# A change to a kernel

A Trainium2 kernel in raw Bass. Each change is traced through the code before it is run; then its result is given, and at the end why.

## The inputs

The reference program's inputs, by name, type and shape:

~~~text
x: float32 [4, 1024, 256]
ctx_768: float32 [4, 64, 192]
L0_xattn_Wq: float32 [256, 256]
L0_xattn_bq: float32 [256]
L0_xattn_Wk: float32 [192, 256]
L0_xattn_bk: float32 [256]
L0_xattn_Wv: float32 [192, 256]
L0_xattn_bv: float32 [256]
L0_xattn_Wo: float32 [256, 256]
L0_xattn_bo: float32 [256]
L0_ffn_gate_w: float32 [8, 256]
L0_ffn_sh_gate: float32 [512, 256]
L0_ffn_sh_up: float32 [512, 256]
L0_ffn_sh_down: float32 [256, 512]
L0_ffn_eg: float32 [8, 512, 256]
L0_ffn_eu: float32 [8, 512, 256]
L0_ffn_ed: float32 [8, 256, 512]
~~~

## The kernel

This version passes the check below. Parts that the changes do not touch are left out, as marked.

~~~python
from contextlib import ExitStack
import concourse.bass as bass
from concourse import mybir
ALU = mybir.AluOpType
ACT = mybir.ActivationFunctionType
AX = mybir.AxisListType
F32 = mybir.dt.float32
F16 = mybir.dt.float16
I32 = mybir.dt.int32
P = 128
RSQRT_LINKS = 12
MAGIC = 1597463007.0
def build(nc, x, ctx_t, wq, bq, wk, bk, wv, bv, wo, bo, gate_t, w_all, out):
    B, N, C = x.shape
    CK, BK = ctx_t.shape
    KV = BK // B
    E = w_all.shape[0] // 3 - 1
    HD = 16
    D = C // HD
    HF = C // P
    HH = HD // HF
    F = w_all.shape[2] // HF
    FC = F // P
    T = B * N
    NT = T // P
    GT = 4
    GC = GT * P
    NG = NT // GT
# ... lines 29 to 46 left out
    RT = 4
    XB = 4
    NBUF = 6
    OW = 2 * D + 2
    RP = P // RT
    x_tiles = x.rearrange("b n c -> (b n) c").rearrange("(t p) c -> p t c", p=P)
    out_tiles = out[0:T, :].rearrange("(t p) c -> p t c", p=P)
    with ExitStack() as ctx:
        def sb(name, shape, dt):
            return ctx.enter_context(nc.sbuf_tensor(name, shape, dt))
        def sem(name):
            return ctx.enter_context(nc.semaphore(name))
        bank = [ctx.enter_context(nc.psum_tensor(f"bank{i}", [P, 512], F32)) for i in range(8)]
        x_sb = sb("x_sb", [P, NT, C], F32)
        qx = sb("qx", [P, 2, HF, T], F16)
# ... lines 62 to 90 left out
        ident = sb("ident", [P, P], F16)
        gate_hl = sb("gate_hl", [P, HF, 2, E], F16)
        gate_f = sb("gate_f", [P, HF, E], F32)
        used = [0]
        def carve(shape, dt, parts=P):
            n = 1
            for s in shape:
                n *= s
            cols = n * (2 if dt in (F32, I32) else 1)
            a = arena[0:parts, used[0]:used[0] + cols]
            used[0] += (cols + 15) // 16 * 16
            assert used[0] <= E * 3 * 2 * 1024
            if dt != F16:
                a = a.bitcast(dt)
            if len(shape) == 1:
                return a
            names = "abcde"[:len(shape)]
            return a.rearrange(f"p ({' '.join(names)}) -> p {' '.join(names)}",
                               **{k: v for k, v in zip(names, shape)})
        loads_from = used[0]
        ctx_a = carve([BK], F32)
        ctx_b = carve([BK], F32, CK - P)
        ctx2_a = carve([B, 2, KV], F32)
        ctx2_b = carve([B, 2, KV], F32, CK - P)
        wk_a = carve([C], F32)
        wk_b = carve([C], F32, CK - P)
        wv_a = carve([C], F32)
        wv_b = carve([C], F32, CK - P)
        wq_f = carve([HF, C], F32)
        wo_f = carve([HF, C], F32)
        loads_to = used[0]
        wq_hl = carve([2, HF, C], F16)
        wo_hl = carve([2, HF, C], F16)
        bq_c = carve([HF], F32)
        bk_c = carve([HF], F32)
        bv_r = carve([C], F32, 1)
        bo_r = carve([C], F32, 1)
        ones_r = carve([P], F32, 1)
        ones_f = carve([P], F32)
        bo_bc = carve([C], F32)
        k_f = carve([HF, BK], F32)
        k_h = carve([HF, BK], F16)
        k_l = carve([HF, BK], F16)
        head_mask = carve([HH], F16)
        k_blk = carve([2, B, HF, HH, KV], F16)
        v_blk_h = carve([B, HD // 2, OW], F16)
        v_blk_l = carve([B, HD // 2, 2 * D], F16)
# ... lines 138 to 158 stand in the diff
        xn = carve([2, GT, C], F32)
# ... lines 160 to 170 stand in the diff
        p_l = carve([2, 4, 512], F16)
        r_sum = carve([UT, HD], F32)
        o_f = carve([2, UT, C], F32)
        o_t = carve([2, UT, 2, HF, P], F16)
        used[0] = loads_from
        o_hl = carve([2, UT, 2, C], F16)
        assert used[0] <= loads_to
        used[0] = shared_from
        x2 = carve([2, GT, C], F32)
        x2_hl = carve([XB, GT, 2, C], F16)
        route = [carve([E * NT], F32) for _ in range(7)]
        pick_et = carve([E, NT], F16)
# ... lines 183 to 186 left out
        used[0] = 12 * 2048
# ... lines 188 to 190 left out
        m1 = sb("m1", [P, NT], F32)
        m2 = sb("m2", [P, NT], F32)
        rk = sb("rk", [P, NT], F32)
        w1 = sb("w1", [P, NT], F32)
        w2 = sb("w2", [P, NT], F32)
# ... lines 196 to 200 left out
        big_end = sb("big_end", [P, E], F32)
        big_e = sb("big_e", [P, E], F32)
        small_e = sb("small_e", [P, E], F32)
        small_end = sb("small_end", [P, E], F32)
        limit_e = sb("limit_e", [P, E], F32)
# ... lines 206 to 211 stand in the diff
        h_h = h_hl[:, :, 0]
        h_l = h_hl[:, :, 1]
        r_a, r_b, pick1, pick2 = [a.rearrange("p (t e) -> p t e", e=E) for a in route[0:4]]
# ... lines 215 to 222 stand in the diff
        bo_ready = sem("bo_ready")
# ... lines 224 to 234 stand in the diff
        xnl_ready = sem("xnl_ready")
        xt_ready = sem("xt_ready")
        xt_copied = sem("xt_copied")
        q_ready = sem("q_ready")
        qf_ready = sem("qf_ready")
        qh_ready = sem("qh_ready")
        ql_ready = sem("ql_ready")
        bo_added = sem("bo_added")
# ... lines 243 to 245 left out
        mt_ready = sem("mt_ready")
        mt_copied = sem("mt_copied")
# ... lines 248 to 300 left out
        sp_y = sem("sp_y")
        sp_w = sem("sp_w")
        sp_w_mul = sem("sp_w_mul")
        wt_ready = sem("wt_ready")
        wt_stored = sem("wt_stored")
# ... lines 306 to 324 stand in the diff
        NK = len(steps)
        first_step = [steps.index((n, 0)) for n in range(NSL)]
        last_step = [first_step[n] + (1 if big[n] else 0) for n in range(NSL)]
        def buffers(n):
            q = rank_of[n] % 2
# ... lines 330 to 344 left out
        def splits_of(k):
            lo, hi = SPLITS.get(k, (0, 0))
            return range(lo, hi)
        def weights_split(eng):
            for r in range(4):
                eng.wait_ge(w_lo[r], (3 * (E + 1) + 3 - r) // 4)
        def known(u, lag):
            return 0 <= u - lag < NU
        def rsqrt(dve, link, var, ve, bit, t, y):
            link(dve.tensor_scalar(ve, var, EPS, None, ALU.add))
            link(dve.tensor_scalar(bit, ve.bitcast(I32), 1, None, ALU.logical_shift_right))
            link(dve.tensor_scalar(y.bitcast(I32), bit, -1.0, MAGIC, ALU.mult, ALU.add))
            for _ in range(3):
                link(dve.scalar_tensor_tensor(out=t, in0=y, scalar=-0.5, in1=y, op0=ALU.mult, op1=ALU.mult))
                link(dve.tensor_tensor(t, t, ve, ALU.mult))
# ... lines 360 to 389 stand in the diff
                sp.dma_start(w_stage[:, q % 4, :], w_all[q]).then_inc(w_loaded[q % 4], 16)
            for q in range(4):
                load_w(q)
            rows_t = rows_d.rearrange("(t p) c -> p t c", p=P)
            for v in range(NU):
                sp.wait_ge(ol_ready, v + 1)
                if v >= 2:
                    sp.wait_ge(y_ready, v - 1)
                for t in range(UT):
                    sp.dma_start_transpose(o_t[:, v % 2, t].rearrange("p s h q -> p (s h) q"),
# ... lines 400 to 403 left out
            def transpose_x2(g):
                sp.wait_ge(x2l_ready, g + 1)
# ... lines 406 to 419 left out
            for q in range(NG + 5, 3 * (E + 1)):
                load_w(q)
                if q == 17:
                    sp.wait_ge(wt_ready, 1)
                    sp.dma_start(rows_t[:, :, C:RW], r_b).then_inc(wt_stored, 16)
            sp.wait_ge(place_ready, 1)
            for n in range(NSL):
                for r in buffers(n):
                    sp.wait_ge(x_got[r], 16 * (uses(n) + 1))
# ... lines 429 to 434 left out
        def _(pool):
# ... lines 436 to 440 left out
            pool.memset(ones_f, 1.0).then_inc(const_ready, 1)
            pool.memset(v_blk_h, 0.0).then_inc(const_ready, 1)
            pool.memset(v_blk_l, 0.0).then_inc(const_ready, 1)
            pool.iota(rank[:, :], pattern=[[-1, E]], base=E, channel_multiplier=0,
                      allow_small_or_imprecise_dtypes=True).then_inc(const_ready, 1)
            pool.memset(tri[:, :], 1.0).then_inc(const_ready, 1)
            pool.memset(ones_h[:, :], 1.0).then_inc(const_ready, 1)
            pool.iota(tile_step[:, :], pattern=[[P, NT + 1]], base=0, channel_multiplier=0,
                      allow_small_or_imprecise_dtypes=True).then_inc(const_ready, 1)
            pool.iota(slot_no[:, 0:NBIG], pattern=[[2, NBIG]], base=0, channel_multiplier=0,
                      allow_small_or_imprecise_dtypes=True).then_inc(const_ready, 1)
            pool.iota(slot_no[:, NBIG:NSL], pattern=[[1, NSM]], base=0, channel_multiplier=0,
                      allow_small_or_imprecise_dtypes=True).then_inc(const_ready, 1)
            pool.iota(lane_iota[:, :], pattern=[[1, P]], base=0, channel_multiplier=0,
                      allow_small_or_imprecise_dtypes=True).then_inc(const_ready, 1)
            pool.iota(slot_iota[:, :], pattern=[[1, NS]], base=0, channel_multiplier=0,
                      allow_small_or_imprecise_dtypes=True).then_inc(const_ready, 1)
            pool.iota(pick_no[:, :], pattern=[[1, PICKS]], base=1, channel_multiplier=0,
                      allow_small_or_imprecise_dtypes=True).then_inc(const_ready, 1)
            pool.iota(lane_no[:, :], pattern=[[0, 1]], base=0, channel_multiplier=1,
                      allow_small_or_imprecise_dtypes=True).then_inc(const_ready, 1)
            pool.iota(dump_row[:, :], pattern=[[0, 1]], base=P + T, channel_multiplier=1,
                      allow_small_or_imprecise_dtypes=True).then_inc(const_ready, 1)
            pool.wait_ge(const_ready, 19)
            pool.affine_select(out=tri[:, :], in_=tri[:, :], compare_op=ALU.is_gt, fill=0.0, base=0,
                               pattern=[[1, P]], channel_multiplier=-1).then_inc(const_ready, 1)
            pool.affine_select(out=ident[:, :], in_=ident[:, :], compare_op=ALU.not_equal, fill=1.0, base=0,
                               pattern=[[-1, P]], channel_multiplier=1).then_inc(const_ready, 1)
            pool.affine_select(out=head_mask, in_=head_mask, compare_op=ALU.is_ge, fill=0.0, base=0,
                               pattern=[[-D, HH]], channel_multiplier=1).then_inc(const_ready, 1)
            pool.wait_ge(const_ready, 22)
            pool.affine_select(out=head_mask, in_=head_mask, compare_op=ALU.is_ge, fill=0.0, base=D - 1,
                               pattern=[[D, HH]], channel_multiplier=-1).then_inc(const_ready, 1)
            for r in range(RT):
                rows = neg_ind[r * RP:(r + 1) * RP]
                pool.wait_ge(const_ready, N_CONST - 6 + r)
                pool.affine_select(out=rows, in_=rows, compare_op=ALU.not_equal, fill=-1.0, base=-2 * r,
                                   pattern=[[-HH, HF], [-1, 2], [0, KV]],
                                   channel_multiplier=1).then_inc(const_ready, 1)
# ... lines 480 to 501 stand in the diff
                        v = u - 2
                        pool.wait_ge(oh_ready, v + 1)
                        if v >= 2:
                            pool.wait_ge(ot_got[v % 2], 16 * UT * (v // 2))
                        pool.tensor_tensor(o_hl[:, v % 2, :, 1], o_f[:, v % 2], o_hl[:, v % 2, :, 0],
                                           ALU.subtract).then_inc(ol_ready, 1)
                    if known(u, 0):
                        k = RT * u + r
# ... lines 510 to 512 left out
                        pool.tensor_tensor(p_l[:, u % 2, r], p_f[:, r], p_h[:, u % 2, r],
                                           ALU.subtract).then_inc(pl_ready, 1)
# ... lines 515 to 523 left out
            def scatter(n):
                pool.wait_ge(sp_y, n + 1)
                if n == 0:
                    pool.wait_ge(out_stored, 16 * (NG + 1))
# ... lines 528 to 530 left out
                for r, i in zip(buffers(n), columns(n)):
                    pool.indirect_dma_start(
                        out=out, out_offset=bass.IndirectOffsetOnAxis(ap=map_i[:, 1, i:i + 1], axis=0),
                        in_=y_sb[:, r], in_offset=None, compute_op=ALU.add).then_inc(y_out[r], 16)
            def store_out(g):
                pool.wait_ge(ffn_added, g + 1)
                pool.dma_start(out_tiles[:, g * GT:(g + 1) * GT, :],
                               x_sb[:, g * GT:(g + 1) * GT, :]).then_inc(out_stored, 16)
            AHEAD = 3
            for q in range(1, 3 * (E + 1), 2):
                w = w_sh[:, q] if q < 3 else w_qs[:, q - 3]
                pool.wait_ge(w_hi, q + 1)
                pool.tensor_tensor(w[:, 1], w_stage[:, q % 4, :], w[:, 0], ALU.subtract).then_inc(w_lo[q % 4], 1)
                if q == 21:
                    for g in range(NGB - 1):
                        store_out(g)
                    pool.dma_start(out[T:T + P, :], x_sb[:, 0, :]).then_inc(out_stored, 16)
                    pool.wait_ge(place_ready, 1)
                    pool.wait_ge(wt_stored, 16)
                    for r in range(XB):
                        pool.wait_ge(x2_stored[r], 16 * (NG // XB))
# ... lines 552 to 554 left out
            for g in range(NGB - 1, NG):
                store_out(g)
            for n in range(NSL):
                if n + AHEAD < NSL:
                    gather(n + AHEAD)
                if n >= 2:
                    scatter(n - 2)
            for n in range(NSL - 2, NSL):
# ... lines 563 to 607 stand in the diff
                act.wait_ge(w_loaded[q % 4], 16 * (q // 4 + 1))
                act.copy(w[:, 0], w_stage[:, q % 4, :]).then_inc(w_hi, 1)
            def exps(u, r):
                k = RT * u + r
# ... lines 612 to 614 left out
                act.activation(p_f[:, r], bank[r][:, :], ACT.Exp, scale=exp_scale).then_inc(exp_ready, 1)
            def cast_p(u, r):
                k = RT * u + r
# ... lines 618 to 620 left out
                act.copy(p_h[:, u % 2, r], p_f[:, r]).then_inc(ph_ready, 1)
            def unit(u):
# ... lines 623 to 627 left out
                if known(u, 2):
# ... lines 629 to 632 left out
                    act.copy(o_hl[:, v % 2, :, 0], o_f[:, v % 2]).then_inc(oh_ready, 1)
# ... lines 634 to 642 left out
            def norm2(g):
                if g >= 2:
                    act.wait_ge(x2l_ready, g - 1)
                for i in range(GT):
                    t = GT * g + i
                    ins = act.activation(x2[:, g % 2, i], x_sb[:, t, :], ACT.Identity,
                                         scale=rstd2[:, t:t + 1], bias=shift2[:, t:t + 1])
# ... lines 650 to 655 left out
            def shared_step(k):
# ... lines 657 to 674 left out
                act.copy(h_h[:, hc % 2], h_f[:, hc % 2]).then_inc(hh_ready, 1)
# ... lines 676 to 680 left out
            def slot_step(k):
# ... lines 682 to 686 left out
                if k >= 1 and not is_big(k - 1):
# ... lines 688 to 691 left out
                    act.copy(ht[:, m % 2], bank[4][:, :].bitcast(F16).rearrange(
                        "p (s f t) -> p s f t", s=2, f=FC)).then_inc(sp_ht_copied, 1)
                if k < NK:
# ... lines 695 to 697 left out
                    act.copy(h_sp[:, k % 3, 0], h_f[:, k % 2]).then_inc(sp_hh, 1)
            for k in range(NK + 1):
                slot_step(k)
        @block.vector
        def _(dve):
            links = [0]
            def link(ins):
# ... lines 705 to 776 stand in the diff
            dve.tensor_scalar(exp_scale, flag[:, 1:2], SCALE, None, ALU.mult).then_inc(scale_ready, 1)
            def clip(u, r):
                if known(u, 0):
                    dve.wait_ge(st_scored, RT * u + r + 1)
                    dve.tensor_scalar(bank[r][:, :], bank[r][:, :], CLIP, -CLIP, ALU.min,
                                      ALU.max).then_inc(st_clipped, 1)
            def normalise(v):
                dve.wait_ge(pv_ready, v + 1)
                for t in range(UT):
                    ins = dve.reciprocal(r_sum[:, t].rearrange("p (j h) -> p j h", h=2),
                                         bank[4 + t][:, 0:HD // 2 * OW].rearrange(
                                             "p (j w) -> p j w", w=OW)[:, :, 2 * D:OW])
# ... lines 789 to 792 left out
                for t in range(UT):
                    ins = dve.tensor_tensor(
# ... lines 795 to 806 left out
            def residual(v):
                dve.wait_ge(y_ready, v + 1)
                if v == 0:
                    dve.wait_ge(bo_added, NG)
                xu = x_sb[:, bass.ts(v, UT), :]
                dve.tensor_tensor(xu, xu, bank[6][:, :].rearrange("p (t c) -> p t c", t=UT),
                                  ALU.add).then_inc(y_added, 1)
# ... lines 814 to 1020 left out
            def add_shared(n):
                dve.wait_ge(down_used, FC * (n + 1))
                for i in range(GT // 2):
                    xt = x_sb[:, GT * n + 2 * i:GT * n + 2 * i + 2, :]
                    ins = dve.tensor_tensor(xt, xt, bank[4 + i][:, :].rearrange("p (t c) -> p t c", t=2), ALU.add)
# ... lines 1026 to 1031 left out
            def lane_weights(n):
# ... lines 1033 to 1037 left out
                dve.tensor_tensor(pick_w[:, r[0]:r[-1] + 1], held,
                                  slot_1h[:, at:at + 1, :].to_broadcast([P, len(r), E]), ALU.mult).then_inc(sp_w_mul, 1)
                dve.wait_ge(sp_w_mul, n + 1)
                dve.tensor_reduce(lane_w[:, r[0]:r[-1] + 1], pick_w[:, r[0]:r[-1] + 1], AX.X,
                                  ALU.add).then_inc(sp_w, 1)
            def slot_step(k):
                if k < NK:
# ... lines 1045 to 1047 left out
                    dve.tensor_tensor(h_f[:, k % 2], bank[2 + k % 2][:, :], act_g[:, k % 2],
                                      ALU.mult).then_inc(sp_h, 1)
                if k >= 2 and last_step[steps[k - 2][0]] == k - 2:
# ... lines 1051 to 1060 left out
                    for t, a in enumerate(r):
                        ins = dve.tensor_scalar(y_sb[:, a], bank[5 + n % 3][:, bass.ts(t, C)],
                                                lane_w[:, a:a + 1], None, ALU.mult)
                    ins.then_inc(sp_y, 1)
                if k < NK:
                    dve.wait_ge(sp_hh, k + 1)
                    dve.tensor_tensor(h_sp[:, k % 3, 1], h_f[:, k % 2], h_sp[:, k % 3, 0],
                                      ALU.subtract).then_inc(sp_hl, 1)
                if k < NK and steps[k][1] == 0:
                    lane_weights(steps[k][0])
            for k in range(NK + 2):
                slot_step(k)
        @block.tensor
# ... lines 1074 to 1147 stand in the diff
                if u > 0:
                    pe.wait_ge(exp_ready, RT * u)
                for hf in range(HF):
                    for i, (a, c) in enumerate(THREE):
                        for r in range(RT):
                            rows = slice(r * RP, (r + 1) * RP)
                            ins = mm(bank[r][:, bass.ts(hf, UC)],
                                     k_blk[rows, a, u // UB, hf, 2 * r:2 * r + 2, :].rearrange("p h k -> p (h k)"),
                                     qx[rows, c, hf, bass.ts(u, UC)], hf == 0 and i == 0, False)
                            if hf == HF - 1 and i == 2:
                                ins.then_inc(st_scored, 1)
            def subtract_max(u, r):
                pe.wait_ge(st_clipped, RT * u + r + 1)
                rows = slice(r * RP, (r + 1) * RP)
                for hf in range(HF):
                    ins = mm(bank[r][:, bass.ts(hf, UC)], neg_ind[rows, hf].rearrange("p a k -> p (a k)"),
                             m_t[rows, bass.ts(u, UC)], False, True)
                ins.then_inc(st_ready, 1)
            def weigh(u):
# ... lines 1167 to 1169 left out
                for r in range(RT):
                    pe.wait_ge(pl_ready, RT * u + r + 1)
# ... lines 1172 to 1221 left out
            def count():
# ... lines 1223 to 1382 left out
~~~

## The check

Each version is built for the chip and then run in the instruction-level simulator with its race detector on. The run must end, and the outputs must be finite and agree with the reference within bounds. A version can fail by a data race, a semaphore race, a deadlock, NaN or inf, wrong values, a read of memory that it has not written, or a refusal by the build. The simulator fills memory that was never written with NaN and refuses most reads of bytes that still belong to an earlier tile.

## Change 1, to the kernel above

~~~diff
--- before.py
+++ after.py
@@ -138,21 +138,16 @@
         neg_ind = carve([HF, 2, KV], F16)
         m_t = carve([T], F16)
         stats = carve([2, GT, 6], F32)
-        mean_var = carve([2, GT, 2], F32)
+        stats1 = carve([NT, 6], F32)
         mv2 = carve([NT, 2], F32)
         ve2 = carve([NT], F32)
         bits2 = carve([NT], I32)
         t2 = carve([NT], F32)
         rstd2 = carve([NT], F32)
         shift2 = carve([NT], F32)
-        var_eps = carve([2, GT], F32)
-        rstd = carve([2, GT], F32)
-        bits = carve([2, GT], I32)
-        newton = carve([2, GT], F32)
         q_sum = carve([NG * HF + HF], F32)
         flag = carve([4], F32)
         exp_scale = carve([1], F32)
-        carrier = carve([1], F32)
         m_raw = carve([2, GT, HD], F32)
         m_cl = carve([2, GT, RT, RP], F16)
         shared_from = used[0]
@@ -160,11 +155,7 @@
         xn_h = carve([2, GT, C], F16)
         xn_l = carve([2, GT, C], F16)
         xn_t = carve([2, 2, HF, GC], F16)
-        q_from = used[0]
         q_f = carve([2, HF, GC], F32)
-        used[0] = q_from
-        v_f = carve([B, C], F32)
-        v_hh = carve([B, C], F16)
         used[0] = shared_from
         p_f = carve([4, 512], F32)
         p_h = carve([2, 4, 512], F16)
@@ -206,6 +197,8 @@
         jump_e = sb("jump_e", [P, E], F32)
         pos_f = sb("pos_f", [P, TOP, NT], F32)
         hidden = sb("hidden", [P, 6 * GC], F32)
+        v_f = hidden[:, 0:B * C].rearrange("p (b c) -> p b c", b=B)
+        v_hh = hidden[:, B * C:B * C + B * C // 2].bitcast(F16).rearrange("p (b c) -> p b c", b=B)
         act_g = hidden[:, 0:2 * GC].rearrange("p (r n) -> p r n", r=2)
         h_f = hidden[:, 2 * GC:4 * GC].rearrange("p (r n) -> p r n", r=2)
         h_hl = hidden[:, 4 * GC:6 * GC].bitcast(F16).rearrange("p (r s n) -> p r s n", r=2, s=2)
@@ -215,8 +208,10 @@
         run_et, pos_et = [a.rearrange("p (e t) -> p e t", e=E) for a in route[4:6]]
         one_et = route[6]
         const_ready = sem("const_ready")
-        kv_loaded = sem("kv_loaded")
-        x_loaded = [sem("x_loaded0"), sem("x_loaded1")]
+        k_loaded = sem("k_loaded")
+        q_loaded = sem("q_loaded")
+        v_loaded = sem("v_loaded")
+        x_loaded = [sem(f"x_loaded{g}") for g in range(NG)]
         w_loaded = [sem(f"w_loaded{i}") for i in range(4)]
         k_ready = sem("k_ready")
         v_ready = sem("v_ready")
@@ -224,11 +219,16 @@
         k_copied = sem("k_copied")
         v_copied = sem("v_copied")
         bo_copied = sem("bo_copied")
+        wq_hi = sem("wq_hi")
+        xn_dve = sem("xn_dve")
+        wq_lo = sem("wq_lo")
         proj_split = sem("proj_split")
+        kh_ready = sem("kh_ready")
+        klo_ready = sem("klo_ready")
+        moments_ready = sem("moments_ready")
         kblk_ready = sem("kblk_ready")
         vblk_ready = sem("vblk_ready")
         dve_link = sem("dve_link")
-        ln1_link = sem("ln1_link")
         ln2_link = sem("ln2_link")
         xn_ready = sem("xn_ready")
         xnh_ready = sem("xnh_ready")
@@ -306,19 +306,13 @@
         block = ctx.enter_context(nc.Block())
         LAST_LAG = 4
         N_CONST = 29
-        N_KV = 17
-        def batches(eng, body):
-            body(0)
-            with eng.Fori(1, B) as b:
-                body(b)
+        N_K, N_Q, N_V = 5, 3, 9
+        AHEAD_XN = 1
+        SCORES_WITH = {2: (0,), 3: (1,), 4: (2,), 5: (3,), 6: (4,), 7: (5, 6), 8: (7,)}
+        DVE_TILES = {n: (GT - 1,) if n >= 3 else () for n in range(NG)}
         def run_units(body):
             for u in range(NU + LAST_LAG):
                 body(u)
-        def apart(eng, sem_, value, settled, count):
-            if not isinstance(value, int):
-                value = eng.to_reg(value)
-            eng.wait_ge(settled, count)
-            eng.wait_ge(sem_, value)
         big = [(n + 1) * NBIG // NSL > n * NBIG // NSL for n in range(NSL)]
         rank_of = [sum(big[:n]) if big[n] else n - sum(big[:n]) for n in range(NSL)]
         steps = [(n, st) for n in range(NSL) for st in range(2 if big[n] else 1)]
@@ -360,30 +354,31 @@
                 link(dve.scalar_tensor_tensor(out=y, in0=t, scalar=1.5, in1=y, op0=ALU.add, op1=ALU.mult))
         @block.sync
         def _(sp):
-            sp.dma_start(ctx_a, ctx_t[0:P, :]).then_inc(kv_loaded, 16)
-            sp.dma_start(ctx_b, ctx_t[P:CK, :]).then_inc(kv_loaded, 16)
-            sp.dma_start(wk_a, wk[0:P, :]).then_inc(kv_loaded, 16)
-            sp.dma_start(wk_b, wk[P:CK, :]).then_inc(kv_loaded, 16)
-            sp.dma_start(bk_c, bk).then_inc(kv_loaded, 16)
-            sp.dma_start(bq_c, bq).then_inc(kv_loaded, 16)
+            def load_x(g):
+                sp.dma_start(x_sb[:, g * GT:(g + 1) * GT, :],
+                             x_tiles[:, g * GT:(g + 1) * GT, :]).then_inc(x_loaded[g], 16)
+            sp.dma_start(ctx_a, ctx_t[0:P, :]).then_inc(k_loaded, 16)
+            sp.dma_start(wk_a, wk[0:P, :]).then_inc(k_loaded, 16)
+            sp.dma_start(ctx_b, ctx_t[P:CK, :]).then_inc(k_loaded, 16)
+            sp.dma_start(wk_b, wk[P:CK, :]).then_inc(k_loaded, 16)
+            load_x(0)
+            sp.dma_start(bk_c, bk).then_inc(k_loaded, 16)
+            sp.dma_start(wq_f, wq.rearrange("(h p) c -> p h c", p=P)).then_inc(q_loaded, 16)
+            load_x(1)
+            sp.dma_start(bq_c, bq).then_inc(q_loaded, 16)
+            sp.dma_start(bo_r, bo.rearrange("(a c) -> a c", a=1)).then_inc(q_loaded, 16)
+            for g in range(2, NG):
+                load_x(g)
             for a in range(2):
                 sp.dma_start(ctx2_a[:, :, a, :], ctx_t[0:P, :].rearrange("p (b k) -> p b k", b=B)
-                             ).then_inc(kv_loaded, 16)
+                             ).then_inc(v_loaded, 16)
                 sp.dma_start(ctx2_b[:, :, a, :], ctx_t[P:CK, :].rearrange("p (b k) -> p b k", b=B)
-                             ).then_inc(kv_loaded, 16)
-            sp.dma_start(x_sb[:, 0:GT, :], x_tiles[:, 0:GT, :]).then_inc(x_loaded[0], 16)
-            sp.dma_start(wq_f, wq.rearrange("(h p) c -> p h c", p=P)).then_inc(kv_loaded, 16)
-            sp.dma_start(wv_a, wv[0:P, :]).then_inc(kv_loaded, 16)
-            sp.dma_start(wv_b, wv[P:CK, :]).then_inc(kv_loaded, 16)
-            sp.dma_start(bv_r, bv.rearrange("(a c) -> a c", a=1)).then_inc(kv_loaded, 16)
-            sp.dma_start(bo_r, bo.rearrange("(a c) -> a c", a=1)).then_inc(kv_loaded, 16)
-            sp.dma_start(wo_f, wo.rearrange("(h p) c -> p h c", p=P)).then_inc(kv_loaded, 16)
-            sp.dma_start(gate_f[:, :, :], gate_t.rearrange("(h p) e -> p h e", p=P)).then_inc(kv_loaded, 16)
-            for g in range(1, NG):
-                if g >= 2:
-                    sp.wait_ge(x_loaded[g % 2], 16 * (g // 2))
-                sp.dma_start(x_sb[:, g * GT:(g + 1) * GT, :],
-                             x_tiles[:, g * GT:(g + 1) * GT, :]).then_inc(x_loaded[g % 2], 16)
+                             ).then_inc(v_loaded, 16)
+            sp.dma_start(wv_a, wv[0:P, :]).then_inc(v_loaded, 16)
+            sp.dma_start(wv_b, wv[P:CK, :]).then_inc(v_loaded, 16)
+            sp.dma_start(bv_r, bv.rearrange("(a c) -> a c", a=1)).then_inc(v_loaded, 16)
+            sp.dma_start(wo_f, wo.rearrange("(h p) c -> p h c", p=P)).then_inc(v_loaded, 16)
+            sp.dma_start(gate_f[:, :, :], gate_t.rearrange("(h p) e -> p h e", p=P)).then_inc(v_loaded, 16)
             def load_w(q):
                 if q >= 4:
                     sp.wait_ge(w_lo[q % 4], q // 4)
@@ -480,22 +475,39 @@
             for h2 in range(2):
                 pool.wait_ge(const_ready, N_CONST - 2 + h2)
                 pool.memset(v_blk_h[h2 * KV:(h2 + 1) * KV, :, :, 2 * D + h2:2 * D + h2 + 1], 1.0).then_inc(const_ready, 1)
+            pool.wait_ge(const_ready, N_CONST)
+            pool.wait_ge(wq_hi, 1)
+            pool.tensor_tensor(wq_hl[:, 1], wq_f, wq_hl[:, 0], ALU.subtract).then_inc(wq_lo, 1)
+            def normal_low(n):
+                pool.wait_ge(xnh_ready, n + 1)
+                if n >= 2:
+                    pool.wait_ge(xt_ready, n - 1)
+                pool.tensor_tensor(xn_l[:, n % 2], xn[:, n % 2], xn_h[:, n % 2], ALU.subtract).then_inc(xnl_ready, 1)
+            def add_bo(n):
+                xg = x_sb[:, bass.ts(n, GT), :]
+                pool.tensor_tensor(xg, xg, bo_bc.unsqueeze(1).to_broadcast([P, GT, C]),
+                                   ALU.add).then_inc(bo_added, 1)
+            def query_low(n):
+                for hf in range(HF):
+                    pool.wait_ge(qh_ready, HF * n + hf + 1)
+                    pool.tensor_tensor(qx[:, 1, hf, bass.ts(n, GC)], q_f[:, n % 2, hf],
+                                       qx[:, 0, hf, bass.ts(n, GC)], ALU.subtract).then_inc(ql_ready, 1)
+            def key_low(b):
+                pool.wait_ge(kh_ready, 2)
+                for hf in range(HF):
+                    pool.tensor_tensor(
+                        k_blk[:, 1, b, hf],
+                        k_l[:, hf, bass.ts(b, KV)].unsqueeze(1).to_broadcast([P, HH, KV]),
+                        head_mask.unsqueeze(2).to_broadcast([P, HH, KV]), ALU.mult).then_inc(klo_ready, 1)
+            normal_low(0)
             pool.wait_ge(bo_copied, 1)
-            def phase1(b):
-                for s in range(2):
-                    n = 2 * b + s
-                    pool.wait_ge(xnh_ready, n + 1)
-                    if not isinstance(b, int):
-                        pool.wait_ge(xt_ready, GT * (n - 1))
-                    pool.tensor_tensor(xn_l[:, s], xn[:, s], xn_h[:, s], ALU.subtract).then_inc(xnl_ready, 1)
-                    xg = x_sb[:, bass.ts(n, GT), :]
-                    pool.tensor_tensor(xg, xg, bo_bc.unsqueeze(1).to_broadcast([P, GT, C]),
-                                       ALU.add).then_inc(bo_added, 1)
-                    for hf in range(HF):
-                        pool.wait_ge(qh_ready, HF * n + hf + 1)
-                        pool.tensor_tensor(qx[:, 1, hf, bass.ts(n, GC)], q_f[:, s, hf],
-                                           qx[:, 0, hf, bass.ts(n, GC)], ALU.subtract).then_inc(ql_ready, 1)
-            batches(pool, phase1)
+            for n in range(NG):
+                if n + 1 < NG:
+                    normal_low(n + 1)
+                add_bo(n)
+                query_low(n)
+                if 1 <= n <= B:
+                    key_low(n - 1)
             def unit(u):
                 for r in range(RT):
                     if r == 2 and known(u, 2):
@@ -563,45 +575,67 @@
                 scatter(n)
         @block.scalar
         def _(act):
+            act.wait_ge(q_loaded, 16 * N_Q)
+            act.copy(wq_hl[:, 0], wq_f).then_inc(wq_hi, 1)
             for hf in range(HF):
                 act.wait_ge(k_ready, hf + 1)
                 act.activation(k_f[:, hf], bank[hf][:, 0:BK], ACT.Identity, bias=bk_c[:, hf:hf + 1],
                                accum_out=q_sum[:, NG * HF + hf:NG * HF + hf + 1]).then_inc(k_copied, 1)
-            for b in range(B):
+            act.wait_ge(bo_ready, 1)
+            act.copy(bo_bc, bank[7][:, 0:C]).then_inc(bo_copied, 1)
+            act.wait_ge(const_ready, N_CONST)
+            def normal(n):
+                act.wait_ge(moments_ready, 1 if n < 2 else 2)
+                if n >= 2:
+                    act.wait_ge(xnl_ready, n - 1)
+                for i in range(GT):
+                    t = GT * n + i
+                    if i not in DVE_TILES[n]:
+                        ins = act.activation(xn[:, n % 2, i], x_sb[:, t, :], ACT.Identity,
+                                             scale=rstd2[:, t:t + 1], bias=shift2[:, t:t + 1])
+                ins.then_inc(xn_ready, 1)
+                act.wait_ge(xn_ready, n + 1)
+                if DVE_TILES[n]:
+                    act.wait_ge(xn_dve, sum(len(DVE_TILES[m]) > 0 for m in range(n + 1)))
+                if n >= 2:
+                    act.wait_ge(xt_ready, n - 1)
+                act.copy(xn_h[:, n % 2], xn[:, n % 2]).then_inc(xnh_ready, 1)
+            def copy_xt(n):
+                act.wait_ge(xt_ready, n + 1)
+                if n >= 2:
+                    act.wait_ge(q_ready, HF * (n - 1))
+                for a in range(2):
+                    act.copy(xn_t[:, n % 2, :, :, bass.ts(a, 2 * P)].rearrange("p s h (i t) -> p i s h t", i=2),
+                             bank[a][:, :].bitcast(F16).rearrange("p (i s h t) -> p i s h t", i=2, s=2, h=HF)
+                             ).then_inc(xt_copied, 1)
+            def query(n):
+                for hf in range(HF):
+                    act.wait_ge(q_ready, HF * n + hf + 1)
+                    if n >= 2:
+                        act.wait_ge(ql_ready, HF * (n - 2) + hf + 1)
+                    act.activation(q_f[:, n % 2, hf], bank[2 + hf][:, :], ACT.Identity, bias=bq_c[:, hf:hf + 1],
+                                   accum_out=q_sum[:, HF * n + hf:HF * n + hf + 1]).then_inc(qf_ready, 1)
+                for hf in range(HF):
+                    act.wait_ge(qf_ready, HF * n + hf + 1)
+                    act.copy(qx[:, 0, hf, bass.ts(n, GC)], q_f[:, n % 2, hf]).then_inc(qh_ready, 1)
+            def copy_max(n):
+                act.wait_ge(mt_ready, n + 1)
+                act.copy(m_t[:, bass.ts(n, GC)], bank[6][:, 0:256].bitcast(F16)).then_inc(mt_copied, 1)
+            def copy_v(b):
                 act.wait_ge(v_ready, b + 1)
-                act.copy(v_f[:, b], bank[2 + b][:, 0:C]).then_inc(v_copied, 1)
-            act.wait_ge(bo_ready, 1)
-            act.copy(bo_bc, bank[6][:, 0:C]).then_inc(bo_copied, 1)
-            act.wait_ge(const_ready, N_CONST)
-            def phase1(b):
-                loop = not isinstance(b, int)
-                for s in range(2):
-                    n = 2 * b + s
-                    act.wait_ge(xn_ready, n + 1)
-                    if loop:
-                        act.wait_ge(xt_ready, GT * (n - 1))
-                    act.copy(xn_h[:, s], xn[:, s]).then_inc(xnh_ready, 1)
-                    for i in range(GT):
-                        act.wait_ge(xt_ready, GT * n + i + 1)
-                        if loop and i == 0:
-                            act.wait_ge(q_ready, HF * (n - 1))
-                        act.copy(xn_t[:, s, :, :, bass.ts(i, P)],
-                                 bank[i % 2][:, 0:256].bitcast(F16).rearrange("p (s h t) -> p s h t", s=2, h=HF)
-                                 ).then_inc(xt_copied, 1)
-                    for hf in range(HF):
-                        act.wait_ge(q_ready, HF * n + hf + 1)
-                        if loop:
-                            act.wait_ge(ql_ready, HF * (n - 2) + hf + 1)
-                        act.activation(q_f[:, s, hf], bank[2 + hf][:, :], ACT.Identity, bias=bq_c[:, hf:hf + 1],
-                                       accum_out=q_sum[:, bass.ds(HF * n + hf, 1)]).then_inc(qf_ready, 1)
-                        act.wait_ge(qf_ready, HF * n + hf + 1)
-                        act.copy(qx[:, 0, hf, bass.ts(n, GC)], q_f[:, s, hf]).then_inc(qh_ready, 1)
-                    if loop or s == 1:
-                        act.wait_ge(mt_ready, n)
-                        act.copy(m_t[:, bass.ts(n - 1, GC)], bank[6][:, 0:256].bitcast(F16)).then_inc(mt_copied, 1)
-            batches(act, phase1)
-            act.wait_ge(mt_ready, NG)
-            act.copy(m_t[:, bass.ts(NG - 1, GC)], bank[6][:, 0:256].bitcast(F16)).then_inc(mt_copied, 1)
+                act.copy(v_f[:, b], bank[7][:, 0:C]).then_inc(v_copied, 1)
+            normal(0)
+            for n in range(NG):
+                copy_xt(n)
+                if n + 1 < NG:
+                    normal(n + 1)
+                if n >= 4:
+                    copy_max(n - 4)
+                query(n)
+                if 2 <= n < 2 + B:
+                    copy_v(n - 2)
+            for j in range(NG - 4, NG):
+                copy_max(j)
             act.wait_ge(scale_ready, 1)
             def split_hi(q):
                 w = w_sh[:, q] if q < 3 else w_qs[:, q - 3]
@@ -705,72 +739,78 @@
                 links[0] += 1
                 ins.then_inc(dve_link, 1)
                 dve.wait_ge(dve_link, links[0])
-            dve.wait_ge(kv_loaded, 16 * N_KV)
-            for w, hl in ((wq_f, wq_hl), (wo_f, wo_hl), (gate_f[:, :, :], gate_hl[:, :, :, :].rearrange("p h s e -> p s h e"))):
-                link(dve.tensor_copy(hl[:, 0], w))
-                dve.tensor_tensor(hl[:, 1], w, hl[:, 0], ALU.subtract).then_inc(proj_split, 1)
+            def moments1(g):
+                dve.wait_ge(x_loaded[g], 16)
+                for i in range(GT):
+                    ins = dve.bn_stats(stats1[:, GT * g + i], x_sb[:, GT * g + i, :])
+                link(ins)
+                for i in range(GT):
+                    ins = dve.bn_aggr(mv2[:, GT * g + i], stats1[:, GT * g + i])
+                return ins
+            def scale_and_shift(t, ins):
+                link(ins)
+                rsqrt(dve, link, mv2[:, t, 1], ve2[:, t], bits2[:, t], t2[:, t], rstd2[:, t])
+                dve.scalar_tensor_tensor(out=shift2[:, t], in0=mv2[:, t, 0], scalar=-1.0, in1=rstd2[:, t],
+                                         op0=ALU.mult, op1=ALU.mult).then_inc(moments_ready, 1)
+            moments1(0)
+            scale_and_shift(slice(0, 2 * GT), moments1(1))
             dve.wait_ge(k_copied, HF)
             dve.wait_ge(const_ready, N_CONST)
-            link(dve.tensor_copy(k_h, k_f))
-            link(dve.tensor_tensor(k_l, k_f, k_h, ALU.subtract))
-            for sp_, kk in ((0, k_h), (1, k_l)):
-                for b in range(B):
-                    for hf in range(HF):
-                        dve.tensor_tensor(
-                            k_blk[:, sp_, b, hf],
-                            kk[:, hf, bass.ts(b, KV)].unsqueeze(1).to_broadcast([P, HH, KV]),
-                            head_mask.unsqueeze(2).to_broadcast([P, HH, KV]), ALU.mult).then_inc(kblk_ready, 1)
-            dve.wait_ge(v_copied, B)
-            link(dve.tensor_copy(v_hh, v_f))
-            for h2 in range(2):
-                r = slice(h2 * KV, (h2 + 1) * KV)
-                c = slice(h2 * D, (h2 + 1) * D)
-                vf = v_f[r].rearrange("p b (j h d) -> p b j h d", h=2, d=D)[:, :, :, h2, :]
-                vh = v_hh[r].rearrange("p b (j h d) -> p b j h d", h=2, d=D)[:, :, :, h2, :]
-                dve.tensor_copy(v_blk_h[r, :, :, c], vh).then_inc(vblk_ready, 1)
-                dve.tensor_tensor(v_blk_l[r, :, :, c], vf, vh, ALU.subtract).then_inc(vblk_ready, 1)
-            LN1_LINKS = 2 * GT + RSQRT_LINKS
-            def row_max(n, s):
+            dve.tensor_copy(k_h, k_f).then_inc(kh_ready, 1)
+            dve.wait_ge(kh_ready, 1)
+            dve.tensor_tensor(k_l, k_f, k_h, ALU.subtract).then_inc(kh_ready, 1)
+            for b in range(B):
+                for hf in range(HF):
+                    dve.tensor_tensor(
+                        k_blk[:, 0, b, hf],
+                        k_h[:, hf, bass.ts(b, KV)].unsqueeze(1).to_broadcast([P, HH, KV]),
+                        head_mask.unsqueeze(2).to_broadcast([P, HH, KV]), ALU.mult).then_inc(kblk_ready, 1)
+            for g in range(2, NG):
+                ins = moments1(g)
+            scale_and_shift(slice(2 * GT, NT), ins)
+            def normal(n):
+                if DVE_TILES[n]:
+                    dve.wait_ge(moments_ready, 1 if n < 2 else 2)
+                    if n >= 2:
+                        dve.wait_ge(xnl_ready, n - 1)
+                    for i in DVE_TILES[n]:
+                        t = GT * n + i
+                        ins = dve.tensor_scalar(xn[:, n % 2, i], x_sb[:, t, :], mv2[:, t, 0:1], rstd2[:, t:t + 1],
+                                                ALU.subtract, ALU.mult)
+                    ins.then_inc(xn_dve, 1)
+            def row_max(n):
                 for i in range(GT):
                     for hf in range(HF):
                         dve.wait_ge(smax_ready, HF * (GT * n + i) + hf + 1)
-                        dve.tensor_reduce(m_raw[:, s, i, bass.ts(hf, HH)],
+                        dve.tensor_reduce(m_raw[:, n % 2, i, bass.ts(hf, HH)],
                                           bank[4 + hf][:, :].rearrange("p (h k) -> p h k", h=HH),
                                           AX.X, ALU.max).then_inc(smax_used, 1)
                 dve.wait_ge(smax_used, HF * GT * (n + 1))
-                if not (isinstance(n, int) and n < 1):
-                    dve.wait_ge(mt_ready, n)
-                dve.tensor_scalar(m_cl[:, s, :, :, 0:HD], m_raw[:, s].unsqueeze(2).to_broadcast([P, GT, RT, HD]),
+                if n >= 2:
+                    dve.wait_ge(mt_ready, n - 1)
+                dve.tensor_scalar(m_cl[:, n % 2, :, :, 0:HD], m_raw[:, n % 2].unsqueeze(2).to_broadcast([P, GT, RT, HD]),
                                   -CLIP, CLIP, ALU.max, ALU.min).then_inc(mcl_ready, 1)
-            def phase1(b):
-                loop = not isinstance(b, int)
-                for s in range(2):
-                    n = 2 * b + s
-                    seen = [LN1_LINKS * n]
-                    def link1(ins, hold=True):
-                        seen[0] = seen[0] + 1
-                        ins.then_inc(ln1_link, 1)
-                        if hold:
-                            dve.wait_ge(ln1_link, seen[0])
-                    apart(dve, x_loaded[s], 16 * (b + 1), k_copied, HF)
-                    for i in range(GT):
-                        link1(dve.bn_stats(stats[:, s, i], x_sb[:, bass.ds(GT * n + i, 1), :].squeeze(1)),
-                              i == GT - 1)
-                    dve.memset(carrier, 0.0)
-                    for i in range(GT):
-                        link1(dve.bn_aggr(mean_var[:, s, i], stats[:, s, i]), i == GT - 1)
-                    rsqrt(dve, link1, mean_var[:, s, :, 1], var_eps[:, s], bits[:, s], newton[:, s], rstd[:, s])
-                    if loop:
-                        dve.wait_ge(xnl_ready, n - 1)
-                    for i in range(GT):
-                        ins = dve.tensor_scalar(xn[:, s, i], x_sb[:, bass.ds(GT * n + i, 1), :].squeeze(1),
-                                                mean_var[:, s, i, 0:1], rstd[:, s, i:i + 1],
-                                                ALU.subtract, ALU.mult)
-                    ins.then_inc(xn_ready, 1)
-                    if loop or s == 1:
-                        row_max(n - 1, 1 - s)
-            batches(dve, phase1)
-            row_max(NG - 1, 1)
+            for n in range(3):
+                normal(n)
+            for n in range(NG):
+                if n + 3 < NG:
+                    normal(n + 3)
+                row_max(n)
+                if n == 5:
+                    dve.wait_ge(v_loaded, 16 * N_V)
+                    for w, hl in ((wo_f, wo_hl), (gate_f[:, :, :], gate_hl[:, :, :, :].rearrange("p h s e -> p s h e"))):
+                        link(dve.tensor_copy(hl[:, 0], w))
+                        dve.tensor_tensor(hl[:, 1], w, hl[:, 0], ALU.subtract).then_inc(proj_split, 1)
+                if n == 6:
+                    dve.wait_ge(v_copied, B)
+                    link(dve.tensor_copy(v_hh, v_f))
+                    for h2 in range(2):
+                        r = slice(h2 * KV, (h2 + 1) * KV)
+                        c = slice(h2 * D, (h2 + 1) * D)
+                        vf = v_f[r].rearrange("p b (j h d) -> p b j h d", h=2, d=D)[:, :, :, h2, :]
+                        vh = v_hh[r].rearrange("p b (j h d) -> p b j h d", h=2, d=D)[:, :, :, h2, :]
+                        dve.tensor_copy(v_blk_h[r, :, :, c], vh).then_inc(vblk_ready, 1)
+                        dve.tensor_tensor(v_blk_l[r, :, :, c], vf, vh, ALU.subtract).then_inc(vblk_ready, 1)
             dve.wait_ge(flag_ready, 1)
             link(dve.tensor_reduce(flag[:, 0:1], bank[7][:, 0:HF * NG + HF], AX.X, ALU.add))
             link(dve.tensor_tensor(flag[:, 1:2], flag[:, 0:1], flag[:, 0:1], ALU.is_equal))
@@ -1074,74 +1114,91 @@
         def _(pe):
             def mm(o, a, b, first, last, check=False):
                 return pe.matmul(o, a, b, start=first, stop=last, skip_group_check=not check)
-            pe.wait_ge(kv_loaded, 16 * N_KV)
+            pe.wait_ge(k_loaded, 16 * N_K)
             pe.wait_ge(const_ready, N_CONST)
             for hf in range(HF):
                 mm(bank[hf][:, 0:BK], wk_a[:, bass.ts(hf, P)], ctx_a, True, False)
                 mm(bank[hf][:, 0:BK], wk_b[:, bass.ts(hf, P)], ctx_b, False, True).then_inc(k_ready, 1)
-            for b in range(B):
-                o = bank[2 + b][:, 0:C]
+            pe.wait_ge(q_loaded, 16 * N_Q)
+            mm(bank[7][:, 0:C], ones_r, bo_r, True, True).then_inc(bo_ready, 1)
+            def value_rows(b):
+                pe.wait_ge(v_loaded, 16 * N_V)
+                if b == 0:
+                    pe.wait_ge(bo_copied, 1)
+                else:
+                    pe.wait_ge(v_copied, b)
+                o = bank[7][:, 0:C]
                 mm(o, ctx2_a[:, b].rearrange("p a k -> p (a k)"), wv_a, True, False)
                 mm(o, ctx2_b[:, b].rearrange("p a k -> p (a k)"), wv_b, False, False)
                 mm(o, ones_r, bv_r, False, True).then_inc(v_ready, 1)
-            mm(bank[6][:, 0:C], ones_r, bo_r, True, True).then_inc(bo_ready, 1)
-            pe.wait_ge(proj_split, 3)
-            pe.wait_ge(kblk_ready, 2 * B * HF)
-            pe.wait_ge(v_copied, B)
-            pe.wait_ge(bo_copied, 1)
             THREE = ((0, 0), (0, 1), (1, 0))
-            def row_scores(b, n, s):
+            def row_scores(n):
+                if n == 0:
+                    pe.wait_ge(kblk_ready, B * HF)
                 for i in range(GT):
                     for hf in range(HF):
                         pe.wait_ge(qh_ready, HF * n + hf + 1)
-                        if not (isinstance(n, int) and n == 0 and i == 0):
+                        if n > 0 or i > 0:
                             pe.wait_ge(smax_used, HF * (GT * n + i) + hf - 1)
                         mm(bank[4 + hf][:, :], qx[:, 0, hf, bass.ts(GT * n + i, P)],
-                           k_blk[:, 0, bass.ds(b, 1), hf].rearrange("p a h k -> p (a h k)"),
+                           k_blk[:, 0, n * B // NG, hf].rearrange("p h k -> p (h k)"),
                            True, True).then_inc(smax_ready, 1)
-            def max_t(n, s):
+            def max_t(n):
                 pe.wait_ge(mcl_ready, n + 1)
-                if not (isinstance(n, int) and n == 0):
+                if n >= 1:
                     pe.wait_ge(mt_copied, n)
                 for i in range(GT):
-                    ins = pe.transpose(bank[6][:, 64 * i:64 * i + 64].bitcast(F16),
-                                       m_cl[:, s, i].rearrange("p r h -> p (r h)"), ident[:, :])
+                    c = 64 * i
+                    ins = pe.transpose(bank[6][:, c:c + 64].bitcast(F16),
+                                       m_cl[:, n % 2, i].rearrange("p r h -> p (r h)"), ident[:, :])
                 ins.then_inc(mt_ready, 1)
-            def phase1(b):
-                loop = not isinstance(b, int)
-                for s in range(2):
-                    n = 2 * b + s
-                    if loop or s == 1:
-                        row_scores(b if s == 1 else b - 1, n - 1, 1 - s)
-                    pe.wait_ge(xnl_ready, n + 1)
-                    for i in range(GT):
-                        if loop or s > 0 or i > 1:
-                            pe.wait_ge(xt_copied, GT * n + i - 1)
-                        for sp_ in range(2):
-                            src = (xn_h, xn_l)[sp_]
-                            for hf in range(HF):
-                                c = (sp_ * HF + hf) * 64
-                                ins = pe.transpose(bank[i % 2][:, c:c + 64].bitcast(F16),
-                                                   src[:, s, i, bass.ts(hf, P)], ident[:, :])
-                        ins.then_inc(xt_ready, 1)
-                    pe.wait_ge(xt_copied, GT * (n + 1))
-                    for hf in range(HF):
-                        if loop or s > 0:
-                            pe.wait_ge(qf_ready, HF * (n - 1) + hf + 1)
-                        for i, (a, c) in enumerate(THREE):
-                            for cc in range(HF):
-                                ins = mm(bank[2 + hf][:, :], wq_hl[:, a, cc, bass.ts(hf, P)], xn_t[:, s, c, cc],
-                                         i == 0 and cc == 0, i == 2 and cc == HF - 1)
-                        ins.then_inc(q_ready, 1)
-                    if loop or s == 1:
-                        max_t(n - 1, 1 - s)
-            batches(pe, phase1)
-            row_scores(B - 1, NG - 1, 1)
+            def transpose_xn(n):
+                pe.wait_ge(xnl_ready, n + 1)
+                if n == 0:
+                    pe.wait_ge(k_copied, HF)
+                else:
+                    pe.wait_ge(xt_copied, 2 * n)
+                for i in range(GT):
+                    for sp_ in range(2):
+                        src = (xn_h, xn_l)[sp_]
+                        for hf in range(HF):
+                            c = (i % 2) * 256 + (sp_ * HF + hf) * 64
+                            ins = pe.transpose(bank[i // 2][:, c:c + 64].bitcast(F16),
+                                               src[:, n % 2, i, bass.ts(hf, P)], ident[:, :])
+                ins.then_inc(xt_ready, 1)
+            def query(n):
+                if n == 0:
+                    pe.wait_ge(wq_lo, 1)
+                pe.wait_ge(xt_copied, 2 * (n + 1))
+                for hf in range(HF):
+                    if n > 0:
+                        pe.wait_ge(qf_ready, HF * (n - 1) + hf + 1)
+                    for i, (a, c) in enumerate(THREE):
+                        for cc in range(HF):
+                            ins = mm(bank[2 + hf][:, :], wq_hl[:, a, cc, bass.ts(hf, P)], xn_t[:, n % 2, c, cc],
+                                     i == 0 and cc == 0, i == 2 and cc == HF - 1)
+                    ins.then_inc(q_ready, 1)
+            def scores_with(n):
+                for j in SCORES_WITH.get(n, ()):
+                    row_scores(j)
+                if n >= 3:
+                    max_t(n - 3)
+            for n in range(NG):
+                transpose_xn(n)
+                scores_with(n)
+                query(n)
+                if 1 <= n <= B:
+                    value_rows(n - 1)
+            scores_with(NG)
             pe.wait_ge(qf_ready, NG * HF)
+            pe.wait_ge(v_copied, B)
             mm(bank[7][:, 0:HF * NG + HF], ones_f, q_sum, True, True).then_inc(flag_ready, 1)
-            max_t(NG - 1, 1)
+            max_t(NG - 2)
+            max_t(NG - 1)
             pe.wait_ge(mt_copied, NG)
             pe.wait_ge(ql_ready, NG * HF)
+            pe.wait_ge(klo_ready, B * HF)
+            pe.wait_ge(proj_split, 2)
             pe.wait_ge(vblk_ready, 4)
             pe.wait_ge(scale_ready, 1)
             def scores(u):
~~~

### Trace

1. Hunks in order.
 - Carves: `mean_var`, `var_eps`, `rstd`, `bits`, `newton` and `carrier` go; `stats1` `[NT,6]` arrives; `v_f` and `v_hh` move from the `q_f` alias to `hidden`.
 - Semaphores: `kv_loaded` becomes `k_loaded`/`q_loaded`/`v_loaded`; `x_loaded` is one per group; `wq_hi`, `wq_lo`, `xn_dve`, `kh_ready`, `klo_ready` and `moments_ready` are new.
 - Loops: `batches` and `apart` go; `SCORES_WITH` and `DVE_TILES` arrive.
 - SP: reordered loads. Pool: low parts of `wq`, `xn`, `qx` and `k_blk`, plus `add_bo`. ACT: normalisation, paired transpose copies, delayed `copy_max`, `copy_v` from bank 7. DVE: moments up front, then `row_max`. PE: transposes in banks 0 and 1 for a whole group, values in bank 7, scores two groups late.

2. Sizes. `SCORES_WITH` covers groups 0 to 7, so NG=8, NT=32, T=4096. Two old groups per batch give B=4; HF=2 gives C=256; `v_blk` pairs give KV=64. `v_f` takes `hidden[0:1024]` and `v_hh` takes 1024:1536 as 1024 halves, inside 3072 floats. In the arena `stats1` adds 384 half-columns and 112 disappear, so +272. Summing the carves puts `shared_from` at 30304 and the end of `q_f` at 46688; `o_t` ends at 46752. E is unprinted, but q==21 needs at least eight weight sets. With E=8 the assertion's limit is 49152, and these fit by 2400. Lines 183 to 186 are not shown, so the x2 overlay total cannot be formed past `pick_et` (46432).

3. Load counts. `k_loaded`: ctx_a, wk_a, ctx_b, wk_b, bk_c = 5. `q_loaded`: wq_f, bq_c, bo_r = 3. `v_loaded`: 2×2 plus wv_a, wv_b, bv_r, wo_f, gate_f = 9. All match. Could a partial sum satisfy a wait? The DMA engines reference in the Trainium skill warns about shared semaphores; every wait here is for the full total of its semaphore, so none can. ACT's `bk_c` bias follows `k_ready`, which follows PE's `k_loaded` wait.

4. Moments. `moments1(0)` waits `x_loaded[0]`, issues four `bn_stats`, and links only the last. Are the other three finished when `bn_aggr` reads? DVE is strict FIFO, and the increment sits on the last engine instruction, so its completion covers them. The aggregates of group 0 are covered by the link on group 1's last. `slice(0,8)` and `slice(8,32)` cover `rstd2` and `shift2`. ACT waits 1 for n<2 and 2 afterwards; two increments exist. `shift2 = -mean*rstd` with `scale=rstd2` is the same normalisation as subtract and multiply.

5. The slots of `xn`. For n=3, ACT writes tiles 0 to 2 and DVE tile 3, both after `xnl_ready >= 2`, meaning Pool has finished group 1; that implies `xnh_ready` 2, so ACT's cast of slot 1 is done too. ACT then waits `xn_ready >= 4` and `xn_dve >= 1`. For n=7 the sum is 5, and DVE produces five. `xn_h` and `xn_l` wait `xt_ready >= n-1`, one increment per group now, so the transposes of n-2 are complete.

6. Does `add_bo(n)` overwrite `x_sb` before its readers? Pool issues it after `normal_low(n+1)`, and group n's `xnh_ready` wait came earlier still. That follows ACT and DVE normalisation of group n, which follows the moments. `bo_bc` is closed by `bo_copied`.

7. Banks 0 and 1. Tile i goes to bank i//2 at column (i%2)*256 + (s*2+h)*64; the greatest end is 512. ACT reads `(i s h t)` = 2·2·2·128 = 1024 halves, all written, and sends them to tokens a*256 onward. Destination dims s and h merge (steps 1024, 512), and there are four free dims at most, the layout the SBUF page gives. Reuse waits `xt_copied >= 2n`; the first use waits `k_copied`. `xn_t` reuse waits `q_ready >= 2(n-1)`.

8. Banks 2 and 3: PE waits `qf_ready` per half. `q_f` reuse waits `ql_ready >= 2(n-2)+hf+1`. Bank 7: bo, then `bo_copied`, values with `v_copied >= b`, and the flag sum after `v_copied >= 4`. Banks 4 and 5: the wait is 2(4n+i)+hf-1, which is exactly the previous tile's reduce of the same half. Bank 6: `mt_copied >= n`.

9. `row_max` now waits only `mt_ready >= n-1`. `m_cl[n%2]` was last read by `max_t(n-2)`, whose increment is n-1, which closes it. `m_raw[n%2]` is rewritten by reduces of n with no such wait; is the clip of n-2 finished? `row_max(n-1)` waited `smax_used >= 8n`, whose last increment comes from a DVE instruction queued after that clip. In FIFO order the clip is over.

10. Deadlock, first trips. PE n=0 to 1 needs ACT `normal` only. PE n=2 runs `row_scores(0)`; DVE must have passed `normal(3)` (`xnl_ready` 2), supplied by Pool's `normal_low(1)`. `value_rows(1)` waits `v_copied` 1, and ACT reaches `copy_v(0)` after `query(2)`, already issued on PE.

11. Middle trip, n=4. `max_t(1)` waits `mt_copied` 1. ACT gets to `copy_max(0)` after `normal(5)`, which needs `xn_dve` 3. DVE's `normal(5)` comes after `row_max(1)`, fed by `row_scores(1)` at PE n=3, and it waits `xnl_ready` 4, from Pool n=2. No return to PE n=4's blocked point. At n=6, ACT `normal(7)` needs DVE's `normal(7)`, after `row_max(3)`, fed at PE n=5.

12. Last trips. PE n=7 runs scores 5 and 6, then `max_t(4)`. DVE `row_max(6)` finishes its reduces before waiting `mt_ready` 5, so PE passes; `mt_copied` 4 comes from `copy_max(3)` at ACT n=7, before `query(7)`. In `scores_with(8)`, `row_scores(7)` needs DVE past `v_copied` 4, done at ACT n=5. `max_t(5)` waits `mt_copied` 5, from ACT's tail. `row_max(7)` waits `mt_ready` 6, given by `max_t(5)`. Then `max_t(6)` and `max_t(7)` drain.

13. Keys and projections. `kblk_ready` receives 8 high increments and `row_scores(0)` waits 8. Low keys: Pool waits `kh_ready` 2, gives 8, and PE waits `klo_ready` 8 before `scores`. Pool's operands are all SBUF. `wq_hl` low is awaited by `wq_lo`; `proj_split` gets 2 and 2 are awaited. `v_blk` gives 4.

14. Phase overlay. `p_f`, `p_h`, `p_l` and `o_f` reuse `xn` to `q_f`. ACT's unit waits are partly unseen; PE's first `scores` follows `ql_ready` 16, its own transposes and `mt_copied` 8. That orders every phase 1 reader before anything derived from `st_scored`. `hidden` is read for V before `vblk_ready` 4; later users follow PE.

15. Weighing. No printed access is left open and no wait cycle was found. What remains is the 272-column shift against late weight writes whose waits are not shown, and the unprinted users of removed names. The riskiest new access is DVE's `xn` write beside ACT, closed by `act.wait_ge(xn_dve, ...)` and `dve.wait_ge(xnl_ready, n - 1)`. The forecast is that the version passes.

Verdict before the run: it passes the check (chance of passing: 82 in 100).

### Result

The version passed the check. It also gave the right result on a Trainium2 chip.

## Why change 1 passed

A near version failed with a semaphore race:

~~~text
SemaphoreRace: Activation (I-1578) waits for semaphore $132 xn_ready >= 3, which can be met by DVE (I-3097) (incremented it to 3) and also by Activation (I-1576) (incremented it to 4): on hardware the wait may pass after either.
~~~

From that version to this one (the hunks that bear on the fault; 6 others are left out):

~~~diff
--- before.py
+++ after.py
@@ -221,4 +221,5 @@
         bo_copied = sem("bo_copied")
         wq_hi = sem("wq_hi")
+        xn_dve = sem("xn_dve")
         wq_lo = sem("wq_lo")
         proj_split = sem("proj_split")
@@ -594,5 +595,7 @@
                                              scale=rstd2[:, t:t + 1], bias=shift2[:, t:t + 1])
                 ins.then_inc(xn_ready, 1)
-                act.wait_ge(xn_ready, n + 1 + sum(len(DVE_TILES[m]) > 0 for m in range(n + 1)))
+                act.wait_ge(xn_ready, n + 1)
+                if DVE_TILES[n]:
+                    act.wait_ge(xn_dve, sum(len(DVE_TILES[m]) > 0 for m in range(n + 1)))
                 if n >= 2:
                     act.wait_ge(xt_ready, n - 1)
@@ -776,5 +778,5 @@
                         ins = dve.tensor_scalar(xn[:, n % 2, i], x_sb[:, t, :], mv2[:, t, 0:1], rstd2[:, t:t + 1],
                                                 ALU.subtract, ALU.mult)
-                    ins.then_inc(xn_ready, 1)
+                    ins.then_inc(xn_dve, 1)
             def row_max(n):
                 for i in range(GT):
~~~

The easiest place to break is `normal(n)` on ACT. From group 3 on, ACT writes tiles 0 to 2 of `xn[:, n % 2]`, DVE writes tile 3, and ACT's cast must see both.

The near version counted both engines on `xn_ready`. For n=2, which has no DVE tile, ACT waited for 2+1+0=3. DVE's `normal(3)` needs only `moments_ready` 2 and `xnl_ready` 2. ACT's `normal(2)` needs `xnl_ready` 1, and nothing orders those two writers. DVE's increment for group 3 could therefore be the third. The message shows that: DVE (I-3097) makes it 3, ACT (I-1576) makes it 4, and the wait of I-1578 accepts either. I-1578 is the n=2 wait: the message names no group, but the old formula gives 1, 2, 3, 5 for n=0 to 3 and more after that, so only n=2 waits for 3. The cast could then read a group whose last ACT write was not complete.

Here `ins.then_inc(xn_dve, 1)` takes DVE off that count. Only ACT increments `xn_ready`, so `act.wait_ge(xn_ready, n + 1)` can be met only by group n. `act.wait_ge(xn_dve, ...)` asks 1 to 5 for groups 3 to 7, all from DVE in order. The deciding rule comes from the message: a wait must not be meetable by different unordered increments. The chip run of this version gave the right result; the near version on a chip is not run.

The trace in hindsight. The forecast was right. Step 5 decided it, with `xn_ready >= 4` for ACT and `xn_dve >= 1` for DVE at n=3 and five DVE increments by n=7; step 15 named the `xn_dve` wait again, beside DVE's `xnl_ready` wait. It did not say why one shared count would fail.

One sentence of step 10 is false: PE n=0 to 1 does not need ACT `normal` only. It also waits for Pool's `xnl_ready` and `wq_lo`, for SP's loads on `v_loaded`, and for ACT's `k_copied`, `xt_copied`, `qf_ready` and `bo_copied`; none of these closes a cycle, so the conclusion stands. Recounted: the arena gives 30304, 46688 and 46752, leaving 2400 below 49152 with E=8. Steps 11 and 12 hold for `mt_copied` 1, 4 and 5.

E=8 in step 2, and the late weight writes and unit waits of steps 2, 14 and 15, rested on left-out lines; the pass shows no fault there.

To carry over. When a tile group's writes are split between two engines, check whether one engine's increment for a later group can meet the wait for an earlier one; a semaphore per engine, each counted alone, closes that.
